# A change to a kernel

A Trainium2 kernel in raw Bass. Each change is traced through the code before it is run; then its result is given, and at the end why.

## The inputs

The reference program's inputs, by name, type and shape:

~~~text
L0_attn_x: float32 [1, 1024, 256]
L0_attn_wq: float32 [256, 2048]
L0_attn_w_down: float32 [256, 128]
L0_attn_w_up: float32 [128, 4096]
L0_attn_wo: float32 [2048, 256]
L0_ffn_router_w: float32 [64, 256]
L0_ffn_w1: float32 [64, 96, 256]
L0_ffn_v1: float32 [64, 96, 256]
L0_ffn_w2: float32 [64, 96, 256]
L0_c: float32 [1, 256]
L0_wmod: float32 [256, 1536]
L1_attn_ln_gamma: float32 [256]
L1_attn_ln_beta: float32 [256]
L1_attn_expand: float32 [1088, 256]
L1_attn_project: float32 [256, 512]
L1_attn_pos_mult: float32 []
L1_ffn_gate_w: float32 [8, 256]
L1_ffn_expert_wg: float32 [8, 352, 256]
L1_ffn_expert_wd: float32 [8, 256, 176]
L1_ffn_shared_wg: float32 [704, 256]
L1_ffn_shared_wd: float32 [256, 352]
L1_c: float32 [1, 256]
L1_wmod: float32 [256, 1536]
~~~

## The kernel

This version passes the check below. Parts that the changes do not touch are left out, as marked.

~~~python
from contextlib import ExitStack
import concourse.bass as bass
from concourse import mybir
F32 = mybir.dt.float32
F32R = mybir.dt.float32r
BF16 = mybir.dt.bfloat16
ALU = mybir.AluOpType
ACT = mybir.ActivationFunctionType
AX = mybir.AxisListType.X
P = 128
T = 1024
NT = T // P
D = 256
KD = D // P
H = 16
DH = 128
LAG = 7
QLAG = 3
# ... lines 19 to 21 left out
NSB = SLOTS // P
EPB = P // C0
INFO = 3 * EPB + 2
# ... lines 25 to 31 left out
def wait_pos(eng, sem, count):
    if not isinstance(count, int) or count > 0:
        eng.wait_ge(sem, count)
def finish_modulation(dve, m, gneg, gsign, step):
    dve.tensor_scalar(m[:, :, 1, :], m[:, :, 1, :], 1.0, None, ALU.add).then_inc(step, 1)
    dve.tensor_scalar(gneg[:], m[:, :, 2, :], -1.0, 0.25, ALU.mult, ALU.max).then_inc(step, 1)
    dve.tensor_scalar(gsign[:], m[:, :, 2, :], 0.0, 2.0, ALU.is_ge, ALU.mult).then_inc(step, 1)
    dve.wait_ge(step, 3)
    dve.tensor_tensor(gneg[:], gneg[:], m[:, :, 2, :], ALU.max).then_inc(step, 1)
    dve.wait_ge(step, 4)
    dve.scalar_tensor_tensor(m[:, :, 2, :], gsign[:], -1.0, gneg[:], ALU.add, ALU.mult).then_inc(step, 1)
def modulation(nc, src, cst, late, modv, s_col, x_res, load_sem, norm_sems, stats, mv):
    with ExitStack() as ctx:
        c_col = ctx.enter_context(nc.sbuf_tensor("c_col", [P, 2, KD], F32))
        s_wide = ctx.enter_context(nc.sbuf_tensor("s_wide", [P, KD, P], F32))
        wmod = ctx.enter_context(nc.sbuf_tensor("wmod", [P, KD, 6 * D], F32))
        gneg = ctx.enter_context(nc.sbuf_tensor("gneg", [P, 2, D], F32))
        gsign = ctx.enter_context(nc.sbuf_tensor("gsign", [P, 2, D], F32))
        ps = [ctx.enter_context(nc.psum_tensor(f"mod_ps{i}", [P, 512], F32)) for i in range(3)]
        c_loaded, wmod_loaded, const_loaded = (nc.alloc_semaphore(n) for n in ("c_loaded", "wmod_loaded", "const_loaded"))
        silu_done, wide_done, mod_ready, mod_copied, gate_step = (
            nc.alloc_semaphore(n) for n in ("silu_done", "wide_done", "mod_ready", "mod_copied", "gate_step"))
        with nc.Block() as block:
            @block.sync
            def _(sp):
# ... lines 57 to 63 left out
                for dst, name, loaded in late:
                    sp.dma_start(dst, src[name]).then_inc(loaded, 16)
# ... lines 66 to 68 left out
            def _(act):
                act.wait_ge(c_loaded, 32)
                act.activation(s_col[:], c_col[:], ACT.Silu).then_inc(silu_done, 1)
# ... lines 72 to 80 left out
            def _(dve):
                dve.wait_ge(silu_done, 1)
                for k in range(KD):
                    dve.tensor_copy(s_wide[:, k, :], s_col[:, 0, k:k + 1].to_broadcast([P, P])).then_inc(wide_done, 1)
                dve.wait_ge(load_sem, 16)
                for t in range(NT):
                    tile_stats(dve, norm_sems, norm_sems.norms, x_res[:, t, :], stats, mv, t)
                for n in range(3):
                    dve.wait_ge(mod_ready, n + 1)
                    dve.tensor_copy(modv[:, 0, n * 512:(n + 1) * 512], ps[n][:]).then_inc(mod_copied, 1)
                dve.wait_ge(mod_copied, 3)
                finish_modulation(dve, modv[:, 0].rearrange("p (a b d) -> p a b d", a=2, b=3), gneg, gsign, gate_step)
class NormSems:
    def __init__(self, nc):
        self.stats, self.mv, self.std, self.rstd, self.z, self.h, self.turned, self.copied, self.copied_k1, self.cols = (
            nc.alloc_semaphore("ln_" + n) for n in ("stats", "mv", "std", "rstd", "z", "h", "turned", "copied", "copied_k1", "cols"))
        self.norms = self.turns = self.folded = 0
def tile_stats(dve, sems, norm, x_t, stats, mv, t):
    dve.bn_stats(stats[:, t, :], x_t).then_inc(sems.stats, 1)
    dve.wait_ge(sems.stats, norm * NT + t + 1)
    dve.bn_aggr(mv[:, t, :], stats[:, t, :]).then_inc(sems.mv, 1)
def norm_tiles(nc, tag, sems, x, scale, shift, h, mv, eps_col, hT=None, ident=None, loads=None, next_stats=None):
    with ExitStack() as ctx:
# ... lines 104 to 106 left out
        ps = [ctx.enter_context(nc.psum_tensor(f"{tag}_ps{i}", [P, 512], F32)) for i in range(4)]
        norms, turns = sems.norms, sems.turns
        with nc.Block() as block:
# ... lines 110 to 114 left out
            def _(dve):
                for t in range(NT):
                    dve.scalar_tensor_tensor(z[:, t, :], x[:, t, :], mv[:, t, 0:1], scale, ALU.subtract, ALU.mult).then_inc(sems.z, 1)
# ... lines 118 to 147 left out
def norm_turned(nc, tag, sems, x, scale, shift, hT, mv, ident, eps_col, loads=None):
    with ExitStack() as ctx:
# ... lines 150 to 152 left out
        cols = ctx.enter_context(nc.sbuf_tensor(f"{tag}_cols", [P, 2, KD], F32))
        ps = [[ctx.enter_context(nc.psum_tensor(f"{tag}_ps{k}{i}", [P, 512], F32)) for i in range(2)] for k in range(KD)]
# ... lines 155 to 204 left out
def latent(nc, hT, ckvT, ckv, w_down, ident):
    with ExitStack() as ctx:
        ps = [ctx.enter_context(nc.psum_tensor(f"lat_ps{i}", [P, 512], F32)) for i in range(4)]
        lat_ready, lat_copied, turned, ckv_copied = (nc.alloc_semaphore("lat_" + n) for n in ("ready", "copied", "turned", "ckv_copied"))
        with nc.Block() as block:
            @block.tensor
            def _(pe):
# ... lines 212 to 215 left out
                for c in range(2):
# ... lines 217 to 219 left out
                    mm.then_inc(turned, 1)
            @block.vector
            def _(dve):
                for c in range(2):
                    dve.wait_ge(lat_ready, c + 1)
                    dve.tensor_copy(ckvT[:, c * 512:(c + 1) * 512], ps[c][:]).then_inc(lat_copied, 1)
            @block.scalar
            def _(act):
                for c in range(2):
                    act.wait_ge(turned, c + 1)
                    act.activation(ckv[:, 4 * c:4 * c + 4, :], ps[2 + c][:].rearrange("p (n l) -> p n l", n=4), ACT.Copy).then_inc(ckv_copied, 1)
def attention0(nc, src, hT, ckvT, ckv, outT, wv_t, wo, late_loaded, rope, rope_loaded, ident, ident_b, mask_b):
    with ExitStack() as ctx:
        def sb(name, shape, dt=F32):
# ... lines 234 to 249 stand in the diff
        sems = []
        def sem(n):
# ... lines 252 to 259 stand in the diff
        t_copied = [sem("t_copied0"), sem("t_copied1")]
        pv_done, o_copied, pool_steps = sem("pv_done"), sem("o_copied"), sem("pool_steps")
        wov_ready, wov_copied = sem("wov_ready"), sem("wov_copied")
        wq_d = src["wq_split"].rearrange("(k p) n -> p k n", p=P)
        wk_d = src["w_k"]
        def scores_view(slot, i):
# ... lines 266 to 269 left out
        def steps(eng, step):
# ... lines 271 to 278 left out
            for i in range(3):
                step(H, i, H % 2)
        def at(h, i, u):
            if i < 0:
                h, i, u = h - 1, i + NT, 1 - u
            if i >= NT:
                h, i, u = h + 1, i - NT, 1 - u
# ... lines 286 to 298 stand in the diff
                    for b in range(2):
# ... lines 300 to 330 stand in the diff
                        for bank, lo, hi in parts:
                            top = max(hi, 2 * P)
                            for m, (q, k) in enumerate(((qk_hi, qk_hi), (qk_hi, qk_lo), (qk_lo, qk_hi))):
                                mm = pe.matmul(s_ps[i % 2][:, bank, 0:top - lo], q[u][:, 0, i * P:(i + 1) * P], k[u][:, 1, lo:top],
                                               start=(m == 0), stop=(m == 2 and hi < (i + 1) * P), skip_group_check=True)
# ... lines 336 to 341 stand in the diff
                            before = g - 2 if j == 0 else hp * 4 + tp - 4
                            wait_pos(pe, t_copied[j], before)
                            for kb in range(4 * j, min(4 * j + 4, tp + 1)):
                                mm = pe.transpose(t_ps[j][:, (kb % 4) * P:(kb % 4 + 1) * P],
                                                  probs[tp % 4][:, kb * P:(kb + 1) * P], ident[:])
                            mm.then_inc(t_ready[j], 1)
# ... lines 348 to 368 stand in the diff
                        pe.wait_ge(wov_copied, n - 3)
                    for v in range(2):
                        mm = pe.matmul(s_ps[n // 2 % 2][:, n % 2, v * D:(v + 1) * D], wv_t[:, 2 * n + v, :], wo[:, 2 * n + v, :],
                                       start=(v == 0), stop=True, skip_group_check=True)
                    mm.then_inc(wov_ready, 1)
                pe.wait_ge(wov_copied, H // 2)
# ... lines 375 to 393 stand in the diff
                    if real(h1):
                        dve.wait_ge(exp_done, g)
                        dve.reciprocal(rinv[:, t1 % 4:t1 % 4 + 1], rowsum[:, t1 % 4:t1 % 4 + 1]).then_inc(recip_done, 1)
                    if real(h):
                        dve.wait_ge(s_ready, g + 1)
                        dve.tensor_reduce(nmax[:, i % 4:i % 4 + 1], scores_view(i % 2, i)[0], mybir.AxisListType.XY, ALU.max,
                                          negate=True).then_inc(max_done, 1)
                    if real(hp) and tp >= 4:
                        dve.wait_ge(t_ready[1], hp * 4 + tp - 3)
                        wait_pos(dve, pv_done, g - 3)
                        w = tp - 3
                        dve.tensor_copy(probsT[tp % 2][:, 4:4 + w, :], t_ps[1][:, 0:w * P].rearrange("p (a c) -> p a c", a=w))\
                           .then_inc(t_copied[1], 1)
# ... lines 407 to 432 stand in the diff
                        w = min(tp + 1, 4)
                        act.activation(probsT[tp % 2][:, 0:w, :], t_ps[0][:, 0:w * P].rearrange("p (a c) -> p a c", a=w),
                                       ACT.Copy).then_inc(t_copied[0], 1)
                    if real(h):
                        act.wait_ge(max_done, g + 1)
                        view, parts = scores_view(i % 2, i)
# ... lines 439 to 479 stand in the diff
    with ExitStack() as ctx:
        wo_hi, wo_lo = (ctx.enter_context(nc.sbuf_tensor(f"wo_{n}", [P, H, D], F32R)) for n in ("hi", "lo"))
        o_hi, o_lo = ([ctx.enter_context(nc.sbuf_tensor(f"o_{n}{i}", [P, H, P], F32R)) for i in range(2)] for n in ("hi", "lo"))
        part = [ctx.enter_context(nc.sbuf_tensor(f"wo_part{i}", [P, D], F32)) for i in range(2)]
        ps = [ctx.enter_context(nc.psum_tensor(f"wo_ps{i}", [P, 512], F32)) for i in range(2)]
        y_ready, gated, added, hi_done, lo_done = (nc.alloc_semaphore("wo_" + n) for n in ("ready", "gated", "added", "hi_done", "lo_done"))
        def tile(t):
            return outT[:, :, t * P:(t + 1) * P]
        with nc.Block() as block:
# ... lines 489 to 492 left out
            def _(act):
                act.activation(wo_hi[:], wo[:], ACT.Copy).then_inc(hi_done, 1)
                for t in range(1, NT):
                    if t >= 3:
                        act.wait_ge(y_ready, t - 1)
                    act.activation(o_hi[t % 2][:], tile(t), ACT.Copy).then_inc(hi_done, 1)
# ... lines 499 to 533 left out
def route0(nc, loaded, rw, ones_b, before_b, tok_id, wmod, s_col, mod1, hT, h_stored, info, place, posT, ident):
    with ExitStack() as ctx:
        def sb(name, shape, dt=F32):
            return ctx.enter_context(nc.sbuf_tensor(name, shape, dt))
        def sem(n):
            return nc.alloc_semaphore("r0_" + n)
        s_wide = sb("s_wide1", [P, KD, P])
        mod_ps = [ctx.enter_context(nc.psum_tensor(f"mod1_ps{i}", [P, 512], F32)) for i in range(3)]
        nmax, total, inv = sb("r_nmax", [P, NT]), sb("r_total", [P, NT]), sb("r_inv", [P, NT])
        shifted, ex, marked = sb("r_shifted", [P, NT, E0]), sb("r_ex", [P, NT, E0]), sb("r_marked", [P, NT, E0])
        top = sb("r_top", [P, NT, K0])
# ... lines 545 to 547 left out
        ps = [ctx.enter_context(nc.psum_tensor(f"r_ps{i}", [P, 512], F32)) for i in range(4)]
# ... lines 549 to 636 left out
class ExpertLoads0:
    RING = 4
    def __init__(self, nc, ctx, src, ident):
        def sb(name, shape, dt=F32):
            return ctx.enter_context(nc.sbuf_tensor(name, shape, dt))
        self.src, self.ident = src, ident
# ... lines 643 to 645 left out
        self.slot_c, self.own = sb("slot_c", [P, C0]), sb("e_own", [P, 3 * EPB])
        self.w_ready = [nc.alloc_semaphore(f"e0_w_ready{i}") for i in range(self.RING)]
        self.const_ready, self.y_ready = nc.alloc_semaphore("e0_const_ready"), nc.alloc_semaphore("e0_y_ready")
# ... lines 649 to 655 left out
def experts0(nc, src, load, norm_sems, stats, mv, h_rows, place, info, slot_c, own, posT, mod1, gate, x_res):
    with ExitStack() as ctx:
        def sb(name, shape, dt=F32):
            return ctx.enter_context(nc.sbuf_tensor(name, shape, dt))
        def sem(n):
            return nc.alloc_semaphore("e0_" + n)
        w_up, w_dn, sel, c_col = load.w_up, load.w_dn, load.sel, load.c_col
        w_ready, const_ready, y_ready = load.w_ready, load.const_ready, load.y_ready
# ... lines 664 to 675 left out
        gneg, gsign = sb("gneg1", [P, 2, D]), sb("gsign1", [P, 2, D])
# ... lines 677 to 688 left out
        def real(b):
            return 0 <= b < NSB
# ... lines 691 to 836 left out
        def sb(name, shape, dt=F32):
            return ctx.enter_context(nc.sbuf_tensor(name, shape, dt))
        def sem(n):
            return nc.alloc_semaphore("p1_" + n)
# ... lines 841 to 843 left out
        ps = [ctx.enter_context(nc.psum_tensor(f"p1_ps{i}", [P, 512], F32)) for i in range(8)]
        h_hi, h_lo = sb("h2_hi", [P, KD, T], F32R), sb("h2_lo", [P, KD, T], F32R)
        w_hi, w_lo = sb("expand_hi", [P, KD, 2 * EXP1], F32R), sb("expand_lo", [P, KD, 2 * EXP1], F32R)
        w_v = w[:, :, 6 * QK1:]
        pos_abs, pos_ln, pos_step = (sem(n) for n in ("pos_abs", "pos_ln", "pos_step"))
        hi_done, lo_done, qk_hi = (sem(n) for n in ("hi_done", "lo_done", "qk_hi"))
        qk_ready, qk_copied, v_ready, v_gate, v_done, l_ready, l_gate, l_done = (
            sem(n) for n in ("qk_ready", "qk_copied", "v_ready", "v_gate", "v_done", "l_ready", "l_gate", "l_done"))
# ... lines 852 to 943 left out
        def sb(name, shape, dt=F32):
            return ctx.enter_context(nc.sbuf_tensor(name, shape, dt))
        def sem(n):
            return nc.alloc_semaphore("a1_" + n)
        proj = sb("proj1", [P, 4, D])
        s_sb = [sb(f"s1_{i}", [P, T]) for i in range(2)]
        probs = [sb(f"probs1_{i}", [P, T]) for i in range(3)]
        probsT = [sb(f"probs1T{i}", [P, NT, P]) for i in range(2)]
# ... lines 952 to 955 left out
        o_ps = ctx.enter_context(nc.psum_tensor("o1_ps", [P, 512], F32))
        y_ps = ctx.enter_context(nc.psum_tensor("y1_ps", [P, 512], F32))
        w_loaded, s_ready, biased, max_done, exp_done, recip_done, norm_done, pv_done, o_copied, y_ready, y_step, added = (
            sem(n) for n in ("w_loaded", "s_ready", "biased", "max_done", "exp_done", "recip_done", "norm_done", "pv_done",
                             "o_copied", "y_ready", "y_step", "added"))
        t_ready = [sem("t_ready0"), sem("t_ready1")]
        t_copied = [sem("t_copied0"), sem("t_copied1")]
        parts = [[(0, 0, (i + 1) * P)] if i < 4 else [(0, 0, (i + 1) * P // 2), (1, (i + 1) * P // 2, (i + 1) * P)] for i in range(NT)]
# ... lines 964 to 1070 left out
        def sb(name, shape, dt=F32):
            return ctx.enter_context(nc.sbuf_tensor(name, shape, dt))
# ... lines 1073 to 1077 left out
        top = sb("r1_top", [P, NT, 8])
        ps = ctx.enter_context(nc.psum_tensor("r1_ps", [P, 512], F32))
# ... lines 1080 to 1152 left out
class ExpertWeights1:
    def __init__(self, nc, ctx, src):
        def sb(name, shape, dt=F32):
            return [ctx.enter_context(nc.sbuf_tensor(f"{name}{i}", shape, dt)) for i in range(2)]
        self.src = src
# ... lines 1158 to 1160 left out
        self.ready = [nc.alloc_semaphore(f"w1_ready{i}") for i in range(2)]
        self.up_hi, self.up_split, self.dn_split = (nc.alloc_semaphore("w1_" + n) for n in ("up_hi", "up_split", "dn_split"))
# ... lines 1163 to 1171 left out
def experts1(nc, weights, h_hi, h_lo, combT_hi, combT_lo, gate, x_res, out):
    with ExitStack() as ctx:
        def sb(name, shape, dt=F32):
            return ctx.enter_context(nc.sbuf_tensor(name, shape, dt))
        def sem(n):
            return nc.alloc_semaphore("e1_" + n)
        UNITS, W = 2, T // 2
        wd, wu_hi, wu_lo, wd_hi, wd_lo = weights.wd, weights.wu_hi, weights.wu_lo, weights.wd_hi, weights.wd_lo
        w_ready, up_split, dn_split = weights.ready, weights.up_split, weights.dn_split
# ... lines 1181 to 1198 left out
        def real(c):
            return not isinstance(c, int) or 0 <= c < NC1
        with nc.Block() as block:
# ... lines 1202 to 1232 left out
            def _(pe):
                def product(out, b, g, toks):
                    for k in range(KD):
                        cols = slice((2 * k + g) * P, (2 * k + g + 1) * P)
# ... lines 1237 to 1239 left out
                def step(c, b):
                    if real(c):
                        pe.wait_ge(up_split, c + 1)
                        for q in range(UNITS):
                            toks = slice(q * W, (q + 1) * W)
                            unit = UNITS * c + q
# ... lines 1246 to 1253 left out
                    if real(c - 1):
                        first, last = isinstance(c, int) and c == 1, isinstance(c, int) and c == NC1
# ... lines 1256 to 1281 left out
            def _(dve):
                def step(c, b):
                    if not real(c):
                        return
                    for q in range(UNITS + 1):
# ... lines 1287 to 1292 left out
                        if q >= 1:
                            cols = slice((q - 1) * W, q * W)
# ... lines 1295 to 1309 left out
def rest(nc, src, norm_sems, stats, mv, x_res, row, modv, s_col, ident, mask_b, eps_col, out, stop):
    with ExitStack() as ctx:
        def sb(name, shape, dt=F32):
            return ctx.enter_context(nc.sbuf_tensor(name, shape, dt))
        posT = sb("posT", [P, T], BF16)
        place, info = sb("place", [P, NT, E0]), sb("info", [P, NT, NSB, INFO], BF16)
        load = ExpertLoads0(nc, ctx, src, ident)
        h_rows = nc.dram_tensor("h1_rows", (T, D), F32).ap()
        with ExitStack() as routing:
            h = routing.enter_context(nc.sbuf_tensor("h1", [P, NT, D], F32))
            hT = routing.enter_context(nc.sbuf_tensor("h1T", [P, KD, T], F32))
            rw = routing.enter_context(nc.sbuf_tensor("rw", [P, KD, E0], F32))
            ones_b, before_b = (routing.enter_context(nc.sbuf_tensor(n, [P, P], BF16)) for n in ("ones_b", "before_b"))
            tok_id = routing.enter_context(nc.sbuf_tensor("tok_id", [P, NT, 2], BF16))
            wmod = routing.enter_context(nc.sbuf_tensor("wmod1", [P, KD, 6 * D], F32))
            loaded, h_stored = nc.alloc_semaphore("r0_loaded"), nc.alloc_semaphore("r0_h_stored")
            norms = norm_sems.norms
            def loads(sp):
                for dst, name in ((rw, "router_t"), (ones_b, "ones_b"), (before_b, "before_b"), (tok_id, "tok_id"), (wmod, "wmod1_p")):
                    sp.dma_start(dst[:], src[name]).then_inc(loaded, 16)
                load.constants(sp)
                for t in range(NT):
                    sp.wait_ge(norm_sems.h, norms * NT + t + 1)
                    sp.dma_start(h_rows[t * P:(t + 1) * P, :], h[:, t, :]).then_inc(h_stored, 16)
                for b in range(load.RING):
                    load(sp, b, b)
            norm_tiles(nc, "ln1", norm_sems, x_res, row(0, 4), row(0, 3), h, mv, eps_col, hT, ident, loads)
            route0(nc, loaded, rw, ones_b, before_b, tok_id, wmod, s_col, modv[:, 1], hT, h_stored, info, place, posT, ident)
        experts0(nc, src, load, norm_sems, stats, mv, h_rows, place, info, load.slot_c, load.own, posT, modv[:, 1], row(0, 5), x_res)
    if stop < 3:
        return
    with ExitStack() as ctx:
        def sb(name, shape, dt=F32):
            return ctx.enter_context(nc.sbuf_tensor(name, shape, dt))
        weights = ExpertWeights1(nc, ctx, src)
        layer1(nc, src, norm_sems, stats, mv, x_res, row, ident, mask_b, eps_col, weights)
        if stop < 4:
            return
        h_hi, h_lo = sb("h3_hi", [P, KD, T], F32R), sb("h3_lo", [P, KD, T], F32R)
        combT_hi, combT_lo = sb("combT_hi", [P, T], F32R), sb("combT_lo", [P, T], F32R)
        rw = sb("rw1", [P, KD, E1])
        with nc.sbuf_tensor("h3T", [P, KD, T], F32) as hT:
            rw_loaded = nc.alloc_semaphore("r1_loaded")
            norm_turned(nc, "ln4", norm_sems, x_res, row(1, 4), row(1, 3), hT, mv, ident, eps_col,
                        lambda sp: sp.dma_start(rw[:], src["gate_t"]).then_inc(rw_loaded, 16))
            route1(nc, rw_loaded, rw, hT, combT_hi, combT_lo, h_hi, h_lo, ident)
        experts1(nc, weights, h_hi, h_lo, combT_hi, combT_lo, row(1, 5), x_res, out)
def layer1(nc, src, norm_sems, stats, mv, x_res, row, ident, mask_b, eps_col, weights):
    with ExitStack() as ctx:
        def sb(name, shape, dt=F32):
            return ctx.enter_context(nc.sbuf_tensor(name, shape, dt))
        rows = sb("ln_rows", [P, 2, D])
        hm, hT, mv2 = sb("hm", [P, NT, D]), sb("h2T", [P, KD, T]), sb("mv2", [P, NT, 2])
# ... lines 1363 to 1365 left out
        rows_loaded, w_loaded, pos_loaded = (nc.alloc_semaphore("p1_" + n) for n in ("rows_loaded", "w_loaded", "pos_loaded"))
        def load_rows(sp):
            sp.dma_start(rows[:, 0, :], src["ln_gamma"].to_broadcast([P, D])).then_inc(rows_loaded, 16)
            sp.dma_start(rows[:, 1, :], src["ln_beta"].to_broadcast([P, D])).then_inc(rows_loaded, 16)
            sp.dma_start(w[:], src["expand_t"]).then_inc(w_loaded, 16)
            sp.dma_start(pm[:], src["pos_mult"].to_broadcast([P, 1])).then_inc(pos_loaded, 16)
            sp.dma_start(bias[:], src["rel"]).then_inc(pos_loaded, 16)
            sp.wait_ge(rows_loaded, 32)
        norm_tiles(nc, "ln2", norm_sems, x_res, row(1, 1), row(1, 0), hm, mv, eps_col, loads=load_rows, next_stats=(stats, mv2))
        norm_turned(nc, "ln3", norm_sems, hm, rows[:, 0, :], rows[:, 1, :], hT, mv2, ident, eps_col)
        project1(nc, w_loaded, pos_loaded, w, pm, hT, qT, kT, value, catT, bias, mask_b)
        attend1(nc, src, weights, norm_sems, stats, mv, qT, kT, value, catT, bias, hm, row(1, 2), x_res, ident)
def store(nc, x, out):
    with nc.semaphore("stored") as stored, nc.Block() as block:
        @block.sync
        def _(sp):
            sp.dma_start(out.rearrange("o (n p) d -> p (o n) d", p=P), x[:]).then_inc(stored, 16)
            sp.wait_ge(stored, 16)
def build(nc, src, out, stop=99):
    with ExitStack() as ctx:
        def sb(name, shape, dt=F32):
            return ctx.enter_context(nc.sbuf_tensor(name, shape, dt))
        x_res = sb("x_res", [P, NT, D])
        modv = sb("modv", [P, 2, 6 * D])
        ident, ident_b = sb("ident", [P, P]), sb("ident_b", [P, P], BF16)
        mask_b = sb("mask_b", [P, P], BF16)
        eps_col = sb("eps_col", [P, 1])
        s_col = sb("s_col", [P, 2, KD])
        stats, mv = sb("stats", [P, NT, 6]), sb("mv", [P, NT, 2])
        x_loaded = nc.alloc_semaphore("x_loaded")
        norm_sems = NormSems(nc)
        def row(l, j):
            return modv[:, l, j * D:(j + 1) * D]
        consts = [(ident[:], "ident"), (ident_b[:], "ident_b"), (mask_b[:], "mask_b"), (eps_col[:], "eps")]
        with ExitStack() as inner:
            outT = inner.enter_context(nc.sbuf_tensor("outT", [P, H, T], F32))
# ... lines 1402 to 1408 stand in the diff
                ckv = first.enter_context(nc.sbuf_tensor("ckv", [P, NT, P], F32))
                wv_t = first.enter_context(nc.sbuf_tensor("wv_t", [P, H, P], F32))
                modulation(nc, src, consts + [(w_down[:], "w_down_p")],
                           [(wo[:], "wo_p", late_loaded), (wv_t[:], "wv_t", late_loaded), (rope[:], "rope", rope_loaded)],
                           modv, s_col, x_res, x_loaded, norm_sems, stats, mv)
                norm_turned(nc, "ln0", norm_sems, x_res, row(0, 1), row(0, 0), hT, mv, ident, eps_col)
                latent(nc, hT, ckvT, ckv, w_down, ident)
                done_sems = attention0(nc, src, hT, ckvT, ckv, outT, wv_t, wo, late_loaded, rope, rope_loaded, ident, ident_b, mask_b)
            output0(nc, done_sems, norm_sems, stats, mv, outT, wo, row(0, 2), x_res)
        if stop > 1:
            rest(nc, src, norm_sems, stats, mv, x_res, row, modv, s_col, ident, mask_b, eps_col, out, stop)
        if stop < 4:
            store(nc, x_res, out)
def laid_out(inputs):
    import numpy as np
    a = {k: np.ascontiguousarray(v) for k, v in inputs.items()}
    f32 = np.float32
    wq = a["L0_attn_wq"].reshape(D, H, DH // 2, 2).transpose(0, 1, 3, 2).reshape(D, H * DH)
    wup = a["L0_attn_w_up"].reshape(P, H, 2, DH)
    wk = wup[:, :, 0].reshape(P, H, DH // 2, 2).transpose(0, 1, 3, 2).reshape(P, H * DH)
# ... lines 1429 to 1437 stand in the diff
        "L0_attn_x": a["L0_attn_x"], "wq_split": wq, "w_k": wk, "wv_t": wup[:, :, 1].transpose(2, 1, 0),
        "wo_p": a["L0_attn_wo"].reshape(H, DH, D).transpose(1, 0, 2),
        "w_down_p": a["L0_attn_w_down"].reshape(KD, P, P).transpose(1, 0, 2),
        "L0_c": a["L0_c"], "L1_c": a["L1_c"], "L0_wmod": a["L0_wmod"], "wmod1_p": a["L1_wmod"].reshape(KD, P, 6 * D).transpose(1, 0, 2),
        "rope": table, "ident": np.eye(P, dtype=f32), "ident_b": np.eye(P).astype(bf),
        "mask_b": np.where(upper, -3e38, 0.0).astype(bf), "eps": np.full((P, 1), EPS, f32),
# ... lines 1444 to 1446 left out
    out |= {
        "router_t": a["L0_ffn_router_w"].reshape(E0, KD, P).transpose(2, 1, 0),
        "ones_b": np.ones((P, P)).astype(bf), "before_b": upper.astype(bf),
        "slot_c": np.tile(np.arange(C0, dtype=f32), (P, 1)),
# ... lines 1451 to 1475 left out
def kernel(**inputs):
# ... lines 1477 to 1481 left out
    src = {n: nc.dram_tensor(f"in_{n}", a.shape, _mybir.dt.from_np(a.dtype), kind="ExternalInput").ap() for n, a in arrays.items()}
# ... lines 1483 to 1486 left out
~~~

## The check

Each version is built for the chip and then run in the instruction-level simulator with its race detector on. The run must end, and the outputs must be finite and agree with the reference within bounds. A version can fail by a data race, a semaphore race, a deadlock, NaN or inf, wrong values, a read of memory that it has not written, or a refusal by the build. The simulator fills memory that was never written with NaN and refuses most reads of bytes that still belong to an earlier tile.

## Change 1, to the kernel above

~~~diff
--- before.py
+++ after.py
@@ -234,16 +234,18 @@
             return ctx.enter_context(nc.sbuf_tensor(name, shape, dt))
         def ps(name):
             return ctx.enter_context(nc.psum_tensor(name, [P, 512], F32))
-        w_q = [sb(f"w_q{b}", [P, KD, DH]) for b in range(2)]
-        w_k = [sb(f"w_k{b}", [P, DH]) for b in range(2)]
+        w_qk = [sb(f"w_qk{b}", [P, KD + 1, DH]) for b in range(2)]
+        w_hi = [sb(f"w_hi{b}", [P, KD + 1, DH], F32R) for b in range(2)]
+        w_lo = [sb(f"w_lo{b}", [P, KD + 1, DH], F32R) for b in range(2)]
+        hT_hi, hT_lo = sb("hT_hi", [P, KD, T], F32R), sb("hT_lo", [P, KD, T], F32R)
+        ckvT_hi, ckvT_lo = sb("ckvT_hi", [P, T], F32R), sb("ckvT_lo", [P, T], F32R)
         qk_hi = [sb(f"qk_hi{b}", [P, 2, T], F32R) for b in range(2)]
         qk_lo = [sb(f"qk_lo{b}", [P, 2, T], F32R) for b in range(2)]
-        rope_a = [sb(f"rope_a{b}", [P, 2, DH]) for b in range(2)]
-        rope_b = [sb(f"rope_b{b}", [P, 2, DH]) for b in range(2)]
-        rope_r = [sb(f"rope_r{b}", [P, 2, DH]) for b in range(4)]
-        turned = [sb(f"turned{b}", [P, 2, P]) for b in range(2)]
-        probs = [sb(f"probs{b}", [P, T]) for b in range(4)]
-        probsT = [sb(f"probsT{b}", [P, NT, P]) for b in range(2)]
+        probs = [sb(f"probs{b}", [P, (5 + b) * P]) for b in range(4)]
+        rope_a = [hT[:, 0, b * 512:(b + 1) * 512] for b in range(2)]
+        rope_b = [hT[:, 1, b * 512:(b + 1) * 512] for b in range(2)]
+        rope_r = [ckvT[:, b * 512:(b + 1) * 512] for b in range(2)]
+        probsT = [wv_t[:, b * NT:(b + 1) * NT, :] for b in range(2)]
         nmax, rowsum, rinv = sb("nmax", [P, 4]), sb("rowsum", [P, 4]), sb("rinv", [P, 4])
         s_ps = [ctx.enter_context(nc.psum_tensor(f"s_ps{b}", [P, 2, 512], F32)) for b in range(2)]
         t_ps, o_ps, pj_ps = [ps("t_ps0"), ps("t_ps1")], ps("o_ps"), ps("pj_ps")
@@ -252,8 +254,9 @@
             sems.append(nc.alloc_semaphore("a0_" + n))
             return sems[-1]
         w_ready = [sem("w_ready0"), sem("w_ready1")]
-        proj_done, ab_done, rope_done, qk_turned, qk_copied, qk_split = (
-            sem(n) for n in ("proj_done", "ab_done", "rope_done", "qk_turned", "qk_copied", "qk_split"))
+        x_hi, x_lo, x_lo1, w_hi_done, w_split = (sem(n) for n in ("x_hi", "x_lo", "x_lo1", "w_hi_done", "w_split"))
+        proj_done, ab_done, rope_done, qk_hi_done, qk_split = (
+            sem(n) for n in ("proj_done", "ab_done", "rope_done", "qk_hi_done", "qk_split"))
         s_ready, max_done, exp_done, recip_done, norm_done = (
             sem(n) for n in ("s_ready", "max_done", "exp_done", "recip_done", "norm_done"))
         t_ready = [sem("t_ready0"), sem("t_ready1")]
@@ -286,13 +289,21 @@
             return h, i, u, h * NT + i
         def real(h):
             return not isinstance(h, int) or 0 <= h < H
+        def unit(h, i, u):
+            if i < 0:
+                h, i, u = h - 1, i + NT, 1 - u
+            return h + 1, 1 - u, i // 2, 4 * (h + 1) + i // 2
+        def coming(h):
+            return not isinstance(h, int) or 1 <= h < H
+        def half(j):
+            return slice(j // 2 * 512, (j // 2 + 1) * 512)
         with nc.Block() as block:
             @block.sync
             def _(sp):
                 def load(h, b):
-                    wait_pos(sp, proj_done, NT * (h - 1))
-                    sp.dma_start(w_q[b][:], wq_d[:, :, bass.ds(h * DH, DH)]).then_inc(w_ready[b], 16)
-                    sp.dma_start(w_k[b][:], wk_d[:, bass.ds(h * DH, DH)]).then_inc(w_ready[b], 16)
+                    wait_pos(sp, w_split, h - 1)
+                    sp.dma_start(w_qk[b][:, 0:KD, :], wq_d[:, :, bass.ds(h * DH, DH)]).then_inc(w_ready[b], 16)
+                    sp.dma_start(w_qk[b][:, KD, :], wk_d[:, bass.ds(h * DH, DH)]).then_inc(w_ready[b], 16)
                 load(0, 0)
                 load(1, 1)
                 with sp.Fori(1, H // 2) as pair:
@@ -300,31 +311,25 @@
                         load(2 * pair + b, b)
             @block.tensor
             def _(pe):
-                def project(h, i, u, n):
+                def project(h, u, j, n):
                     wait_pos(pe, ab_done, n)
-                    pe.wait_ge(w_ready[u], 16 * h + 32 - 16 * u)
-                    for k in range(KD):
-                        pe.matmul(pj_ps[:, 0:DH], hT[:, k, i * P:(i + 1) * P], w_q[u][:, k, :],
-                                  start=(k == 0), stop=(k == KD - 1))
-                    pe.matmul(pj_ps[:, DH:2 * DH], ckvT[:, i * P:(i + 1) * P], w_k[u][:],
-                              start=False, stop=True, skip_group_check=True).then_inc(proj_done, 1)
-                def turn_qk(n, b, g):
-                    pe.wait_ge(rope_done, n + 1)
-                    wait_pos(pe, o_copied, g - 3)
-                    wait_pos(pe, qk_copied, n)
-                    for j in range(2):
-                        mm = pe.transpose(o_ps[:, (2 + j) * P:(3 + j) * P], rope_r[b][:, j, :], ident[:])
-                    mm.then_inc(qk_turned, 1)
+                    if j == 0:
+                        pe.wait_ge(w_split, h + 1)
+                    parts = [(k, hT_hi[:, k, half(j)], hT_lo[:, k, half(j)]) for k in range(KD)]
+                    if j % 2:
+                        parts = [(KD, ckvT_hi[:, half(j)], ckvT_lo[:, half(j)])]
+                    for m, (k, x_h, x_l) in enumerate(parts):
+                        pe.matmul(pj_ps[:], w_hi[u][:, k, :], x_h, start=(m == 0), stop=False)
+                        pe.matmul(pj_ps[:], w_lo[u][:, k, :], x_h, start=False, stop=False)
+                        mm = pe.matmul(pj_ps[:], w_hi[u][:, k, :], x_l, start=False, stop=(m == len(parts) - 1))
+                    mm.then_inc(proj_done, 1)
                 def step(h, i, u):
                     g = h * NT + i
-                    hn, tn, un, n = at(h, i + LAG, u)
                     hp, tp, up, _ = at(h, i - 2, u)
                     hv, tv, _, _ = at(h, i - 3, u)
-                    hl = at(h, i + LAG - QLAG, u)[0]
-                    if real(hl):
-                        turn_qk(n - QLAG, (i + LAG - QLAG) % 4, g)
                     if real(h):
-                        pe.wait_ge(qk_split, g + (2 if i == 0 else 1))
+                        if i % 4 == 0:
+                            pe.wait_ge(qk_split, 4 * h + 2 + i // 2)
                         wait_pos(pe, exp_done, g - 1)
                         _, parts = scores_view(i % 2, i)
                         d0 = i * P
@@ -336,6 +341,10 @@
                         mm = pe.matmul(s_ps[i % 2][:, bank, d0 - lo:d0 - lo + P], ident_b[:], mask_b[:],
                                        start=False, stop=True, skip_group_check=True)
                         mm.then_inc(s_ready, 1)
+                    if i % 2:
+                        hn, un, j, n = unit(h, i, u)
+                        if coming(hn):
+                            project(hn, un, j, n)
                     if real(hp):
                         pe.wait_ge(norm_done, g - 1)
                         for j in range(tp // 4 + 1):
@@ -348,21 +357,23 @@
                     if real(hv):
                         pe.wait_ge(t_copied[0], g - 2)
                         wait_pos(pe, o_copied, g - 3)
-                        if real(hl):
-                            pe.wait_ge(qk_copied, n - QLAG + 1)
                         for kb in range(tv + 1):
                             if kb == 4:
                                 pe.wait_ge(t_copied[1], hv * 4 + tv - 3)
                             mm = pe.matmul(o_ps[:, 0:P], ckv[:, kb, :], probsT[tv % 2][:, kb, :],
                                            start=(kb == 0), stop=(kb == tv))
                         mm.then_inc(pv_done, 1)
-                    if real(hn):
-                        project(hn, tn, un, n)
                 for n in range(H // 2):
-                    if QLAG <= n < LAG:
-                        turn_qk(n - QLAG, (n - QLAG) % 4, 0)
-                    if n < LAG:
-                        project(0, n, 0, n)
+                    if 3 <= n < 7:
+                        if n == 3:
+                            pe.wait_ge(x_lo, 1)
+                        if n == 4:
+                            pe.wait_ge(x_lo, 2)
+                        if n == 5:
+                            pe.wait_ge(x_lo1, 1)
+                        if n == 6:
+                            pe.wait_ge(x_lo, 3)
+                        project(0, 0, n - 3, n - 3)
                     if n == 0:
                         pe.wait_ge(late_loaded, 32)
                     if n >= 4:
@@ -375,19 +386,19 @@
                 steps(pe, step)
             @block.vector
             def _(dve):
-                def rope_products(i, n, b):
+                def rope_first(j, n):
                     dve.wait_ge(proj_done, n + 1)
                     wait_pos(dve, rope_done, n - 1)
-                    x = pj_ps[:, 0:2 * DH].rearrange("p (a d) -> p a d", a=2)
-                    half, cos, sin = DH // 2, rope[:, 0, i], rope[:, 1, i]
-                    dve.tensor_tensor(rope_a[b][:].rearrange("p a (s d) -> p a s d", s=2), x.rearrange("p a (s d) -> p a s d", s=2),
-                                      cos.unsqueeze(2).to_broadcast([P, 2, 2, half]), ALU.mult)
-                    dve.scalar_tensor_tensor(rope_b[b][:, :, 0:half], x[:, :, half:DH], -1.0, sin, ALU.mult, ALU.mult)
-                    dve.tensor_tensor(rope_b[b][:, :, half:DH], x[:, :, 0:half], sin, ALU.mult).then_inc(ab_done, 1)
+                    dve.tensor_tensor(rope_a[j % 2], pj_ps[:], rope[:, 0, half(j)], ALU.mult)
+                    dve.tensor_tensor(rope_b[j % 2][0:P // 2], pj_ps[P // 2:P, :], rope[P // 2:P, 1, half(j)], ALU.mult)
+                def rope_second(j):
+                    dve.tensor_tensor(rope_b[j % 2][P // 2:P], pj_ps[0:P // 2, :], rope[0:P // 2, 1, half(j)], ALU.mult).then_inc(ab_done, 1)
+                def split_weights(h, u):
+                    dve.wait_ge(w_hi_done, h + 1)
+                    dve.scalar_tensor_tensor(w_lo[u][:, 0:KD, :], w_qk[u][:, 0:KD, :], DH ** -0.5, w_hi[u][:, 0:KD, :], ALU.mult, ALU.subtract)
+                    dve.tensor_tensor(w_lo[u][:, KD, :], w_qk[u][:, KD, :], w_hi[u][:, KD, :], ALU.subtract).then_inc(w_split, 1)
                 def step(h, i, u):
                     g = h * NT + i
-                    hn, tn, un, n = at(h, i + LAG, u)
-                    hl, tl, ul, nl = at(h, i + LAG - QLAG, u)
                     h1, t1, _, _ = at(h, i - 1, u)
                     hp, tp, up, _ = at(h, i - 2, u)
                     ho, to, _, _ = at(h, i - 3, u)
@@ -407,26 +418,47 @@
                     if real(ho):
                         dve.wait_ge(pv_done, g - 2)
                         dve.tensor_copy(outT[:, ho, to * P:(to + 1) * P], o_ps[:, 0:P]).then_inc(o_copied, 1)
-                    if real(hn):
-                        rope_products(tn, n, (i + LAG) % 2)
+                    if i % 2 == 0:
+                        hn, un, j, n = unit(h, i - 1, u)
+                        if coming(hn):
+                            rope_second(j)
+                    if i == 0 and coming(h + 1):
+                        split_weights(h + 1, 1 - u)
+                    if i % 2 == 1:
+                        hn, un, j, n = unit(h, i, u)
+                        if coming(hn):
+                            rope_first(j, n)
+                dve.wait_ge(x_hi, 1)
+                dve.tensor_tensor(hT_lo[:, :, half(0)], hT[:, :, half(0)], hT_hi[:, :, half(0)], ALU.subtract).then_inc(x_lo, 1)
+                split_weights(0, 0)
+                for c in range(2):
+                    dve.wait_ge(x_hi, 2 + 2 * c)
+                    dve.tensor_tensor(ckvT_lo[:, half(2 * c)], ckvT[:, half(2 * c)], ckvT_hi[:, half(2 * c)], ALU.subtract).then_inc(x_lo, 1)
+                dve.wait_ge(x_lo1, 1)
                 dve.wait_ge(rope_loaded, 16)
-                for n in range(LAG):
-                    rope_products(n, n, n % 2)
+                for j in range(4):
+                    rope_first(j, j)
+                    rope_second(j)
                 steps(dve, step)
             @block.scalar
             def _(act):
-                def copy_qk(i, u, n):
-                    act.wait_ge(qk_turned, n + 1)
-                    wait_pos(act, qk_split, n - 1)
-                    x = o_ps[:, 2 * P:4 * P].rearrange("p (a c) -> p a c", a=2)
-                    act.activation(qk_hi[u][:, :, i * P:(i + 1) * P], x, ACT.Copy)
-                    act.activation(turned[i % 2][:], x, ACT.Copy).then_inc(qk_copied, 1)
+                def high_qk(u, j, n):
+                    act.wait_ge(rope_done, n + 1)
+                    act.activation(qk_hi[u][:, j % 2, half(j)], rope_r[j % 2], ACT.Copy).then_inc(qk_hi_done, 1)
+                def high_weights(h, u):
+                    act.wait_ge(w_ready[u], 16 * h + 32 - 16 * u)
+                    wait_pos(act, proj_done, 4 * (h - 1))
+                    act.activation(w_hi[u][:, 0:KD, :], w_qk[u][:, 0:KD, :], ACT.Copy, scale=DH ** -0.5)
+                    act.activation(w_hi[u][:, KD, :], w_qk[u][:, KD, :], ACT.Copy).then_inc(w_hi_done, 1)
                 def step(h, i, u):
                     g = h * NT + i
-                    hl, tl, ul, nl = at(h, i + LAG - QLAG, u)
                     hp, tp, up, _ = at(h, i - 2, u)
-                    if real(hl):
-                        copy_qk(tl, ul, nl)
+                    if i % 2:
+                        hn, un, j, n = unit(h, i - 2, u)
+                        if coming(hn):
+                            high_qk(un, j, n)
+                    if i == 0 and coming(h + 1):
+                        high_weights(h + 1, 1 - u)
                     if real(hp):
                         act.wait_ge(t_ready[0], g - 1)
                         wait_pos(act, pv_done, g - 3)
@@ -439,41 +471,44 @@
                         out = probs[i % 4][:, 0:(i + 1) * P].rearrange("p (a c) -> p a c", a=len(parts))
                         act.activation(out, view, ACT.Exp, bias=nmax[:, i % 4:i % 4 + 1],
                                        accum_out=rowsum[:, i % 4:i % 4 + 1]).then_inc(exp_done, 1)
+                act.activation(hT_hi[:, :, half(0)], hT[:, :, half(0)], ACT.Copy).then_inc(x_hi, 1)
+                high_weights(0, 0)
+                act.activation(ckvT_hi[:, half(0)], ckvT[:, half(0)], ACT.Copy).then_inc(x_hi, 1)
+                act.activation(hT_hi[:, :, half(2)], hT[:, :, half(2)], ACT.Copy).then_inc(x_hi, 1)
+                act.activation(ckvT_hi[:, half(2)], ckvT[:, half(2)], ACT.Copy).then_inc(x_hi, 1)
                 for n in range(H // 2):
-                    if QLAG <= n < LAG:
-                        copy_qk(n - QLAG, 0, n - QLAG)
+                    if n >= 4:
+                        high_qk(0, n - 4, n - 4)
                     act.wait_ge(wov_ready, n + 1)
                     act.activation(wo[:, 2 * n:2 * n + 2, :], s_ps[n // 2 % 2][:, n % 2, :].rearrange("p (v d) -> p v d", v=2),
                                    ACT.Copy).then_inc(wov_copied, 1)
                 steps(act, step)
             @block.gpsimd
             def _(pool):
-                def rope_sum(n, b, r):
+                def rope_sum(j, n):
                     pool.wait_ge(ab_done, n + 1)
-                    wait_pos(pool, qk_turned, n - 3)
-                    pool.tensor_tensor(rope_r[r][:], rope_a[b][:], rope_b[b][:], ALU.add).then_inc(rope_done, 1)
-                def split_qk(i, u, n):
-                    pool.wait_ge(qk_copied, n + 1)
-                    cols = slice(i * P, (i + 1) * P)
-                    pool.tensor_tensor(qk_lo[u][:, :, cols], turned[i % 2][:], qk_hi[u][:, :, cols], ALU.subtract).then_inc(qk_split, 1)
+                    pool.tensor_tensor(rope_r[j % 2], rope_a[j % 2], rope_b[j % 2], ALU.add).then_inc(rope_done, 1)
+                def split_qk(u, j, n):
+                    pool.wait_ge(qk_hi_done, n + 1)
+                    pool.tensor_tensor(qk_lo[u][:, j % 2, half(j)], rope_r[j % 2], qk_hi[u][:, j % 2, half(j)], ALU.subtract).then_inc(qk_split, 1)
                 def step(h, i, u):
                     g = h * NT + i
-                    hn, _, _, n = at(h, i + LAG, u)
-                    hl, tl, ul, nl = at(h, i + LAG - QLAG, u)
                     h1, t1, _, _ = at(h, i - 1, u)
                     if real(h1):
                         pool.wait_ge(recip_done, g)
                         pool.sem_inc(pool_steps, 1)
                         p = probs[t1 % 4][:, 0:(t1 + 1) * P]
                         pool.tensor_scalar(p, p, rinv[:, t1 % 4:t1 % 4 + 1], 1.0, ALU.mult, ALU.mult).then_inc(norm_done, 1)
-                    if real(hl):
-                        split_qk(tl, ul, nl)
-                    if real(hn):
-                        rope_sum(n, (i + LAG) % 2, (i + LAG) % 4)
-                for n in range(LAG):
-                    if n >= QLAG:
-                        split_qk(n - QLAG, 0, n - QLAG)
-                    rope_sum(n, n % 2, n % 4)
+                    hn, un, j, n = unit(h, i - 2 if i % 2 else i - 1, u)
+                    if coming(hn) and i % 2:
+                        split_qk(un, j, n)
+                    elif coming(hn):
+                        rope_sum(j, n)
+                pool.wait_ge(x_hi, 3)
+                pool.tensor_tensor(hT_lo[:, :, half(2)], hT[:, :, half(2)], hT_hi[:, :, half(2)], ALU.subtract).then_inc(x_lo1, 1)
+                for j in range(4):
+                    rope_sum(j, j)
+                    split_qk(0, j, j)
                 steps(pool, step)
     return sems
 def output0(nc, done_sems, norm_sems, stats, mv, outT, wo, gate, x_res):
@@ -1402,7 +1437,7 @@
             wo = inner.enter_context(nc.sbuf_tensor("wo", [P, H, D], F32))
             late_loaded, rope_loaded = nc.alloc_semaphore("late_loaded"), nc.alloc_semaphore("rope_loaded")
             with ExitStack() as first:
-                rope = first.enter_context(nc.sbuf_tensor("rope", [P, 2, NT, 2, DH // 2], F32))
+                rope = first.enter_context(nc.sbuf_tensor("rope", [P, 2, T], F32))
                 w_down = first.enter_context(nc.sbuf_tensor("w_down", [P, KD, P], F32))
                 hT = first.enter_context(nc.sbuf_tensor("hT", [P, KD, T], F32))
                 ckvT = first.enter_context(nc.sbuf_tensor("ckvT", [P, T], F32))
@@ -1429,9 +1464,7 @@
     inv_freq = (1.0 / 10000.0 ** (np.arange(0, DH, 2, dtype=f32) / f32(DH))).astype(f32)
     ang = np.arange(T, dtype=f32)[:, None] * inv_freq[None, :]
     cos, sin = np.cos(ang).astype(f32), np.sin(ang).astype(f32)
-    table = np.stack([cos, sin])
-    table = np.stack([table * f32(DH ** -0.5), table], axis=2)
-    table = table.reshape(2, NT, P, 2, DH // 2).transpose(2, 0, 1, 3, 4)
+    table = np.stack([np.concatenate([cos.T, cos.T]), np.concatenate([sin.T, -sin.T])], axis=1)
     upper = np.arange(P)[None, :] > np.arange(P)[:, None]
     bf = np.dtype("bfloat16")
     out = {
~~~

### Trace

1. Hunks in diff order.
 - Buffers: `w_qk`, `w_hi`, `w_lo`, `hT_hi/lo` and `ckvT_hi/lo` are new. `probs[b]` shrinks to `(5 + b) * P`. `rope_a`, `rope_b` alias `hT`; `rope_r` aliases `ckvT`; `probsT` aliases `wv_t`.
 - Semaphores: `x_hi, x_lo, x_lo1, w_hi_done, w_split, qk_hi_done` come in; `qk_turned` and `qk_copied` go.
 - Helpers: `unit`, `coming`, `half`.
 - SP: loads wait on `w_split`.
 - PE: `project` writes [128, 512] into `pj_ps`; `turn_qk` goes from `o_ps`; the score wait becomes `4 * h + 2 + i // 2`.
 - DVE: `rope_first`, `rope_second`, `split_weights`, low parts of x.
 - ACT: `high_qk`, `high_weights`, high parts of x.
 - Pool: `rope_sum`, `split_qk`, one low part.
 - Host: `rope` becomes [P, 2, T].

2. Values. `table` holds cos twice and then sin.T, -sin.T. `rope_b[0:64]` takes `pj_ps[64:128]` times rows 64..127 (-sin): x1·cos − x2·sin. The other half takes x1·sin. The q scale moves into `w_hi` (`scale=DH ** -0.5`) and `w_lo` (w·scale − hi); the k plane KD is unscaled in both. j = 0, 1, 2, 3 gives q0, k0, q1, k1 through `j % 2` and `half(j)`. hi·hi + lo·hi + hi·lo matches the score code's split.

3. Operand legality. One [128, 512] fp32 output is 2048 bytes, one bank. In `rope_first` both inputs start at partition 64 and the output at 0; the Trainium skill's Vector model holds an instruction when the output's quadrant changes, and its hang case needs two SBUF inputs in different quadrants. Here one input is PSUM. Pool's operands are all SBUF.

4. Does aliasing `hT` destroy unread data? ACT reads half 0 at x_hi = 1 and half 2 at x_hi = 3. Pool reads half 2 before x_lo1 = 1. DVE reads half 0 itself. Before the first `rope_first`, DVE passes `x_hi` 4 and `dve.wait_ge(x_lo1, 1)`, so ACT's and Pool's reads are finished; DVE's own read is covered by `dve.wait_ge(proj_done, n + 1)` in `rope_first`, since PE waited `x_lo` 1 before it projected.

5. Does aliasing `ckvT`? ACT's reads end at x_hi = 2 and 4, and DVE's subtractions precede its first `ab_done`. Pool writes `rope_r` only behind `pool.wait_ge(ab_done, n + 1)`. Latent's reads lie in an earlier block.

6. `probsT` over `wv_t`: PE reads all 16 heads in the wov loop. ACT has waited `wov_ready` 8 before its steps; DVE's first write waits `t_ready[1]`, from PE after that loop. Two slots of NT = 8 blocks fill H = 16 exactly.

7. `probs` extents: slot 0 holds i = 0, 4 and needs 5P; slot 3 holds i = 3, 7 and needs 8P. `(5 + b) * P` is exact.

8. Prologue run. PE n = 3 waits x_lo 1 and w_split 1, then projects j = 0. n = 4 waits x_lo 2 and ab_done 1; n = 5 waits x_lo1 and ab_done 2; n = 6 waits x_lo 3 and ab_done 3. ACT reaches `high_qk(0, 0, 0)` at n = 4 after wov_ready 4, which PE gives at n = 3. Pool sums j = 0, then splits it after qk_hi_done 1. DVE j = 3 needs rope_done 2, sum j = 1, which needs ab_done 2 and split j = 0. No cycle appears.

9. Steady run, head h. At i = 1 PE projects n = 4(h+1), DVE does `rope_first`; i = 2 has `rope_second` and the sum; i = 3 has `high_qk` and the split. For j = 3 these fall at i = 7, then (h+1, 0) and (h+1, 1). Scores at i = 0 need 4h + 2 (columns below 512), at i = 4 need 4h + 4; both are produced earlier. PE places `project` before transposes, and its ab_done count comes from the previous DVE step, so DVE's later wait on `t_ready[1]` closes no loop. In the tail h = H, `unit(H, -1)` gives hn = H and `coming` is false.

10. Reuse. `rope_a` at n waits rope_done n − 1, covering n − 2. Pool's split n − 1 precedes sum n and waits `qk_hi_done` n, which ACT raises after `rope_done` n, so the readers of `rope_r` at n − 2 are finished. `w_hi` waits proj_done 4(h − 1), the last unit of head h − 2; `w_lo` follows through w_hi_done. `w_qk` reload waits w_split h − 1. For odd heads w_ready 16h + 16 is 32 per load. `qk_hi[1-u]` is rewritten at (h, 3), after ACT waited max_done for every score of h − 1.

11. Removed waits: `o_ps` loses its turned half, so only `o_copied` g − 3 is needed there, and it remains. `x_lo` has only DVE as incrementer; Pool has its own `x_lo1`, so no mixed count.

12. Space in bytes per partition. Outer: x_res 8192, modv 12288, masks and identities 1024, small 276, outT 65536, wo 16384, rope 8192, w_down 1024, hT 8192, ckvT 4096, ckv 4096, wv_t 8192: 137492. Attention: weights 9216, x parts 24576, qk parts 32768, probs 13312, small 48: 79920. Total 217412, or 212.3 KiB; before it was about 203.3 KiB. The Trainium skill gives 224 KiB active (229376) and about 208 KiB (212992) after a 16 KiB descriptor scratch. The total is under the first and 4420 over the second. The lines that create `nc` and would fix the scratch are left out, so a refusal is possible but not established.

13. Weighing. Ordering, values, aliases and counts close throughout. The riskiest new access is `rope_a` over `hT`, closed by `dve.wait_ge(x_lo1, 1)` with x_hi 4 and, for DVE's own read, by the wait on `proj_done` in `rope_first`. The one open matter is a refusal for space, met before any run if the full scratch is reserved. The tight sizing of `probs` and the three aliases suggest a layout fitted to the actual budget. The forecast is a pass, with the build's space limit as the main risk.

Verdict before the run: it passes the check (chance of passing: 62 in 100).

### Result

The version was refused by the build.

~~~text
AssertionError: ran out of SBUF while allocating tensor probs2 (dt.float32[128, 896]); need 3584B, have 3104B (base=226240, top=229344)
  line 1517, in kernel: build(nc, src, out)
  line 1451, in build: done_sems = attention0(nc, src, hT, ckvT, ckv, outT, wv_t, wo, late_loaded, rope, rope_loaded, ident, ident_b, mask_b)
  line 244, in attention0: probs = [sb(f"probs{b}", [P, (5 + b) * P]) for b in range(4)]
  line 234, in sb: return ctx.enter_context(nc.sbuf_tensor(name, shape, dt))
~~~

## Trying a fix

Step 12 found the excess over the unreserved space. `probs2` needs 3584 bytes and 3104 remain at base 226240; `probs3` and three small tensors follow, about 4.7 kB short. `modv[:, 1]`, likely idle before `route0`, holds 6144 bytes, exactly `probs` slots 0 and 2.

~~~diff
--- before.py
+++ after.py
@@ -229,5 +229,5 @@
                     act.wait_ge(turned, c + 1)
                     act.activation(ckv[:, 4 * c:4 * c + 4, :], ps[2 + c][:].rearrange("p (n l) -> p n l", n=4), ACT.Copy).then_inc(ckv_copied, 1)
-def attention0(nc, src, hT, ckvT, ckv, outT, wv_t, wo, late_loaded, rope, rope_loaded, ident, ident_b, mask_b):
+def attention0(nc, src, hT, ckvT, ckv, outT, wv_t, wo, late_loaded, rope, rope_loaded, ident, ident_b, mask_b, spare):
     with ExitStack() as ctx:
         def sb(name, shape, dt=F32):
@@ -242,5 +242,5 @@
         qk_hi = [sb(f"qk_hi{b}", [P, 2, T], F32R) for b in range(2)]
         qk_lo = [sb(f"qk_lo{b}", [P, 2, T], F32R) for b in range(2)]
-        probs = [sb(f"probs{b}", [P, (5 + b) * P]) for b in range(4)]
+        probs = [spare[:, 0:5 * P], sb("probs1", [P, 6 * P]), spare[:, 5 * P:12 * P], sb("probs3", [P, 8 * P])]
         rope_a = [hT[:, 0, b * 512:(b + 1) * 512] for b in range(2)]
         rope_b = [hT[:, 1, b * 512:(b + 1) * 512] for b in range(2)]
@@ -1449,5 +1449,6 @@
                 norm_turned(nc, "ln0", norm_sems, x_res, row(0, 1), row(0, 0), hT, mv, ident, eps_col)
                 latent(nc, hT, ckvT, ckv, w_down, ident)
-                done_sems = attention0(nc, src, hT, ckvT, ckv, outT, wv_t, wo, late_loaded, rope, rope_loaded, ident, ident_b, mask_b)
+                done_sems = attention0(nc, src, hT, ckvT, ckv, outT, wv_t, wo, late_loaded, rope, rope_loaded, ident, ident_b, mask_b,
+                                       modv[:, 1])
             output0(nc, done_sems, norm_sems, stats, mv, outT, wo, row(0, 2), x_res)
         if stop > 1:
~~~

Slots 0 and 2 leave the allocator, so the peak falls by 6144 bytes to roughly 227900, under the top of 229344. The printed modulation writes only `modv[:, 0]`, and layer 1's half is first handed out to `route0`. The slots do not overlap and keep their extents. The remaining risks are a left-out use of that half and an ordering or legality fault that the refusal hid; steps 4 to 11 show none. Chance of passing: 85 in 100.

The patched version passed the check.

The pass confirms that freeing 6144 bytes lets the build go through, and that the ordering holds in the simulator; the patched version was not run on a chip. The patch cures the fault for the check and adds no wait. It gives up only the separate storage of two `probs` slots. That `modv[:, 1]` is idle partly rested on left-out lines. "about 4.7 kB" is 4624 bytes by the printed sizes, before any rounding.

## Why change 1 failed

The rule is the Trainium skill's SBUF size: 224 KiB active per partition, about 208 KiB usable after the descriptor scratch, for all tensors live at once. Before the change the printed total of 208196 bytes left about 4,600 to spare. The new split copies outweigh what the aliases, the smaller `probs` and the removed `turned` save by 9216. The message agrees with the reserve: the tensors allocated before `probs2` take 209684 bytes by their printed sizes, yet `base` is 226240, so 16556 bytes more are taken, which is the 16 KiB scratch and 172 bytes. The `top` of 229344 is therefore an address near 224 KiB and not the room for tensors. The patched version's total is 211268.

On a chip. The build refuses this version, so no program exists and nothing reaches a chip.

The trace in hindsight. Steps 12 and 13 went wrong. Step 12 had the right sum and the right limit, but called the refusal "possible but not established" because the lines that would fix the scratch were left out. The Trainium skill states the reserve as part of the trn2 accounting, and nothing printed lowers it, so the overrun should have decided the verdict.

Step 13 put in its place that the tight `probs` sizes and the aliases "suggest a layout fitted to the actual budget". That reads intent into the code; bytes saved by aliasing do not show that the sum fits. Setting the 9216 bytes that the change adds against the about 4,600 that the old version had to spare already showed the overrun.

The ordering in steps 4, 5, 8, 9 and 10 holds against the printed lines. The refused version never ran, but the patched version keeps that order and passed.

To carry over. When a change adds or enlarges SBUF tensors, add up every tensor live at once, outer scopes included, in bytes per partition and compare the sum with the roughly 208 KiB left after the descriptor scratch. A total over that limit settles the verdict, however carefully other buffers are aliased.
